# Semaphore totals for the FFN parameter loads and the weight folding in a two-phase conv + expert-FFN kernel

A Trainium2 kernel in raw Bass, reviewed for correctness before it was run.

## The reference

~~~python
import numpy as np
import jax
import jax.numpy as jnp
def _softmax(x, axis=-1):
    return jax.nn.softmax(x, axis=axis)
def _gelu(x):
    return jax.nn.gelu(x, approximate=True)
def _silu(x):
    return jax.nn.silu(x)
def _sigmoid(x):
    return jax.nn.sigmoid(x)
def _layernorm(x, axis=-1, eps=1e-05):
    m = jnp.mean(x, axis=axis, keepdims=True)
    v = jnp.var(x, axis=axis, keepdims=True)
    return (x - m) / jnp.sqrt(v + eps)
def _scatter_add(tgt, idx, src, axis=0):
    return tgt.at[idx].add(src)
def _segment_sum(src, seg, n):
    return jax.ops.segment_sum(src, seg, n)
kernel_name = 'mk_metaformer_d1_conv_nchw256_r4_a75307'
def setup_inputs(seed: int=0):
    np.random.seed(seed)
    _w = jnp.asarray
    def _rec_inputs():
        import jax
        import jax.numpy as jnp
        _gk = jax.random.key(seed)
        x = -0.0002091 + 1 * jax.random.normal(jax.random.fold_in(_gk, 1), (32, 64, 56, 56), jnp.float32)
        return x
    x = _rec_inputs()
    def _L0_conv_setup():
        import jax, jax.numpy as jnp
        import numpy as np
        K = 10.0
        T = 0.1
        BN_EPS = 1e-05
        @jax.custom_vjp
        def binary_quantize(x):
            return jnp.sign(x)
        def _bq_fwd(x):
            return (jnp.sign(x), x)
        def _bq_bwd(x, g):
            return (K * T * (1.0 - jnp.tanh(x * T) ** 2) * g,)
        binary_quantize.defvjp(_bq_fwd, _bq_bwd)
        def _convalg(x, weight, gamma, beta):
            co = weight.shape[0]
            wf = weight.reshape(co, -1)
            bw = weight - wf.mean(-1).reshape(co, 1, 1, 1)
            std = jnp.std(bw.reshape(co, -1), axis=-1, ddof=1).reshape(co, 1, 1, 1)
            bw = bw / std
            sw = jax.lax.stop_gradient(2.0 ** jnp.round(jnp.log2(jnp.abs(bw).reshape(co, -1).mean(-1)))).reshape(co, 1, 1, 1)
            bwq = binary_quantize(bw) * sw
            ba = binary_quantize(x)
            y = jax.lax.conv_general_dilated(ba, bwq, window_strides=(1, 1), padding=((1, 1), (1, 1)), dimension_numbers=('NCHW', 'OIHW', 'NCHW'))
            mean = y.mean(axis=(0, 2, 3), keepdims=True)
            var = y.var(axis=(0, 2, 3), keepdims=True)
            yn = (y - mean) * jax.lax.rsqrt(var + BN_EPS)
            yn = yn * gamma.reshape(1, -1, 1, 1) + beta.reshape(1, -1, 1, 1)
            return jnp.clip(yn, -1.0, 1.0)
        key = jax.random.key(seed)
        k1, k2 = jax.random.split(key, 2)
        return {'x': jax.random.normal(k1, (32, 64, 56, 56), dtype=jnp.float32), 'weight': jax.random.normal(k2, (64, 64, 3, 3), dtype=jnp.float32) * 0.05, 'gamma': jnp.ones((64,), dtype=jnp.float32), 'beta': jnp.zeros((64,), dtype=jnp.float32)}
    _L0_conv_all = _L0_conv_setup()
    _L0_conv_in = {k: v for k, v in _L0_conv_all.items() if k in ('weight', 'gamma', 'beta')}
    del _L0_conv_all
    def _L0_ffn_setup():
        import jax, jax.numpy as jnp
        import numpy as np
        BN_EPS = 0.001
        def _bn(h, g, b, m, v):
            return g * (h - m) * jax.lax.rsqrt(v + BN_EPS) + b
        key = jax.random.key(seed)
        ks = jax.random.split(key, 8)
        B, F, Df = (64, 16, 64)
        E, H, D = (8, 64, 64)
        s1 = 1.0 / np.sqrt(Df)
        s2 = 1.0 / np.sqrt(H)
        return {'x': jax.random.normal(ks[0], (B, F, Df), jnp.float32), 'Wr': jax.random.normal(ks[1], (Df, E), jnp.float32) * s1, 'br': jnp.zeros((E,), jnp.float32), 'W1': jax.random.normal(ks[2], (E, Df, H), jnp.float32) * s1, 'b1': jnp.zeros((E, H), jnp.float32), 'g1': jnp.ones((E, H), jnp.float32), 'be1': jnp.zeros((E, H), jnp.float32), 'm1': jnp.zeros((E, H), jnp.float32), 'v1': jnp.ones((E, H), jnp.float32), 'W2': jax.random.normal(ks[3], (E, H, H), jnp.float32) * s2, 'b2': jnp.zeros((E, H), jnp.float32), 'g2': jnp.ones((E, H), jnp.float32), 'be2': jnp.zeros((E, H), jnp.float32), 'm2': jnp.zeros((E, H), jnp.float32), 'v2': jnp.ones((E, H), jnp.float32), 'Wo': jax.random.normal(ks[4], (E, H, D), jnp.float32) * s2, 'bo': jnp.zeros((E, D), jnp.float32)}
    _L0_ffn_all = _L0_ffn_setup()
    _L0_ffn_in = {k: v for k, v in _L0_ffn_all.items() if k in ('Wr', 'br', 'W1', 'b1', 'g1', 'be1', 'm1', 'v1', 'W2', 'b2', 'g2', 'be2', 'm2', 'v2', 'Wo', 'bo')}
    del _L0_ffn_all
    return {'x': x, 'L0_conv_weight': _L0_conv_in['weight'], 'L0_conv_gamma': _L0_conv_in['gamma'], 'L0_conv_beta': _L0_conv_in['beta'], 'L0_ffn_Wr': _L0_ffn_in['Wr'], 'L0_ffn_br': _L0_ffn_in['br'], 'L0_ffn_W1': _L0_ffn_in['W1'], 'L0_ffn_b1': _L0_ffn_in['b1'], 'L0_ffn_g1': _L0_ffn_in['g1'], 'L0_ffn_be1': _L0_ffn_in['be1'], 'L0_ffn_m1': _L0_ffn_in['m1'], 'L0_ffn_v1': _L0_ffn_in['v1'], 'L0_ffn_W2': _L0_ffn_in['W2'], 'L0_ffn_b2': _L0_ffn_in['b2'], 'L0_ffn_g2': _L0_ffn_in['g2'], 'L0_ffn_be2': _L0_ffn_in['be2'], 'L0_ffn_m2': _L0_ffn_in['m2'], 'L0_ffn_v2': _L0_ffn_in['v2'], 'L0_ffn_Wo': _L0_ffn_in['Wo'], 'L0_ffn_bo': _L0_ffn_in['bo']}
def reference(x, L0_conv_weight, L0_conv_gamma, L0_conv_beta, L0_ffn_Wr, L0_ffn_br, L0_ffn_W1, L0_ffn_b1, L0_ffn_g1, L0_ffn_be1, L0_ffn_m1, L0_ffn_v1, L0_ffn_W2, L0_ffn_b2, L0_ffn_g2, L0_ffn_be2, L0_ffn_m2, L0_ffn_v2, L0_ffn_Wo, L0_ffn_bo):
    import jax
    import jax.numpy as jnp
    def _L0_conv_ref(x, weight, gamma, beta):
        import jax, jax.numpy as jnp
        import numpy as np
        K = 10.0
        T = 0.1
        BN_EPS = 1e-05
        @jax.custom_vjp
        def binary_quantize(x):
            return jnp.sign(x)
        def _bq_fwd(x):
            return (jnp.sign(x), x)
        def _bq_bwd(x, g):
            return (K * T * (1.0 - jnp.tanh(x * T) ** 2) * g,)
        binary_quantize.defvjp(_bq_fwd, _bq_bwd)
        def _convalg(x, weight, gamma, beta):
            co = weight.shape[0]
            wf = weight.reshape(co, -1)
            bw = weight - wf.mean(-1).reshape(co, 1, 1, 1)
            std = jnp.std(bw.reshape(co, -1), axis=-1, ddof=1).reshape(co, 1, 1, 1)
            bw = bw / std
            sw = jax.lax.stop_gradient(2.0 ** jnp.round(jnp.log2(jnp.abs(bw).reshape(co, -1).mean(-1)))).reshape(co, 1, 1, 1)
            bwq = binary_quantize(bw) * sw
            ba = binary_quantize(x)
            y = jax.lax.conv_general_dilated(ba, bwq, window_strides=(1, 1), padding=((1, 1), (1, 1)), dimension_numbers=('NCHW', 'OIHW', 'NCHW'))
            mean = y.mean(axis=(0, 2, 3), keepdims=True)
            var = y.var(axis=(0, 2, 3), keepdims=True)
            yn = (y - mean) * jax.lax.rsqrt(var + BN_EPS)
            yn = yn * gamma.reshape(1, -1, 1, 1) + beta.reshape(1, -1, 1, 1)
            return jnp.clip(yn, -1.0, 1.0)
        return _convalg(x, weight, gamma, beta)
    def _L0_ffn_ref(x, Wr, br, W1, b1, g1, be1, m1, v1, W2, b2, g2, be2, m2, v2, Wo, bo):
        import jax, jax.numpy as jnp
        import numpy as np
        BN_EPS = 0.001
        def _bn(h, g, b, m, v):
            return g * (h - m) * jax.lax.rsqrt(v + BN_EPS) + b
        feat = jnp.mean(x, axis=0)
        w = jax.nn.softmax(feat @ Wr + br, axis=-1)
        h = jnp.einsum('bfd,edh->bfeh', x, W1) + b1
        h = jax.nn.relu(_bn(h, g1, be1, m1, v1))
        h = jnp.einsum('bfeh,ehk->bfek', h, W2) + b2
        h = jax.nn.relu(_bn(h, g2, be2, m2, v2))
        y = jnp.einsum('bfeh,ehd->bfed', h, Wo) + bo
        return jnp.einsum('bfed,fe->bfd', y, w)
    def _gn(v, G=32, eps=1e-05):
        B_, C_, H_, W_ = v.shape
        g = v.reshape(B_, G, C_ // G, H_, W_)
        m = jnp.mean(g, axis=(2, 3, 4), keepdims=True)
        s = jnp.var(g, axis=(2, 3, 4), keepdims=True)
        return ((g - m) / jnp.sqrt(s + eps)).reshape(v.shape)
    def _ln_c(v, eps=1e-06):
        m = jnp.mean(v, axis=1, keepdims=True)
        s = jnp.var(v, axis=1, keepdims=True)
        return (v - m) / jnp.sqrt(s + eps)
    def _ln_t(v, eps=1e-05):
        m = jnp.mean(v, axis=-1, keepdims=True)
        s = jnp.var(v, axis=-1, keepdims=True)
        return (v - m) / jnp.sqrt(s + eps)
    def _to_tokens(v):
        B_, C_, H_, W_ = v.shape
        return v.reshape(B_, C_, H_ * W_).transpose(0, 2, 1)
    def _from_tokens(t, like):
        B_, C_, H_, W_ = like.shape
        return t.transpose(0, 2, 1).reshape(B_, C_, H_, W_)
    x = x + _L0_conv_ref(_ln_c(x), L0_conv_weight, L0_conv_gamma, L0_conv_beta)
    t = _to_tokens(x)
    t = t + _L0_ffn_ref(_ln_t(t), L0_ffn_Wr, L0_ffn_br, L0_ffn_W1, L0_ffn_b1, L0_ffn_g1, L0_ffn_be1, L0_ffn_m1, L0_ffn_v1, L0_ffn_W2, L0_ffn_b2, L0_ffn_g2, L0_ffn_be2, L0_ffn_m2, L0_ffn_v2, L0_ffn_Wo, L0_ffn_bo)
    x = _from_tokens(t, x)
    return x
_drawn_inputs = setup_inputs
def setup_inputs(seed=0):
    import zlib
    import numpy as np
    out = dict(_drawn_inputs(seed))
    spreads = {'L0_conv_gamma': (1.0, 0.2),
     'L0_conv_beta': (0.0, 0.1),
     'L0_ffn_br': (0.0, 0.329),
     'L0_ffn_b1': (0.0, 0.52),
     'L0_ffn_g1': (1.0, 0.2),
     'L0_ffn_be1': (0.0, 0.501),
     'L0_ffn_m1': (0.0, 0.542),
     'L0_ffn_v1': (1.0, 0.6),
     'L0_ffn_b2': (0.0, 0.38),
     'L0_ffn_g2': (1.0, 0.2),
     'L0_ffn_be2': (0.0, 0.42),
     'L0_ffn_m2': (0.0, 0.359),
     'L0_ffn_v2': (1.0, 0.6),
     'L0_ffn_bo': (0.0, 0.1)}
    factors = {}
    for name, (base, spread) in spreads.items():
        noise = np.random.default_rng([zlib.crc32(name.encode()), seed]).standard_normal(out[name].shape)
        drawn = base * np.exp(spread * noise) if base else spread * noise
        out[name] = jnp.asarray(drawn.astype(out[name].dtype))
    for name, factor in factors.items():
        out[name] = (out[name] * factor).astype(out[name].dtype)
    return out
~~~

## The kernel before

This version deadlocked:

~~~text
DeadlockException: Deadlock detected!
simulate(): machine quiescent with 36 timeline(s) still parked — deadlock:
  core 0 I-1067: parked on DeviceAcquire { device: Engine { engine: PE, component: WAIT_STAGE }, role: OTHER, parts: DeviceParts { mask: 65535, mode: 0 } }
  core 0 I-1067: parked on SemWait { wait: SyncWait { sync_type: semaphore, id: 118, ant_name: Some("a_signed"), wait_mode: sem_ge_imm, wait_value: Some(121), wait_reg: None }, receive_overhead_ns: 29 }
  core 0 I-1068: parked on DeviceAcquire { device: Engine { engine: PE, component: WAIT_STAGE }, role: OTHER, parts: DeviceParts { mask: 65535, mode: 0 } }
  core 0 I-1070: parked on DeviceAcquire { device: Engine { engine: PE, component: WAIT_STAGE }, role: OTHER, parts: DeviceParts { mask: 65535, mode: 0 } }
  core 0 I-1071: parked on DeviceAcquire { device: Engine { engine: PE, component: WAIT_STAGE }, role: OTHER, parts: DeviceParts { mask: 65535, mode: 0 } }
  core 0 I-1073: parked on DeviceAcquire { device: Engine { engine: PE, component: WAIT_STAGE }, role: OTHER, parts: DeviceParts { mask: 65535, mode: 0 } }
  core 0 I-1074: parked on DeviceAcquire { device: Engine { engine: PE, component: WAIT_STAGE }, role: OTHER, parts: DeviceParts { mask: 65535, mode: 0 } }
  core 0 I-1076: parked on DeviceAcquire { device: Engine { engine: PE, component: WAIT_STAGE }, role: OTHER, parts: DeviceParts { mask: 65535, mode: 0 } }
[cut]
~~~

Parts that the change does not touch are left out, as marked.

~~~python
from contextlib import ExitStack
import concourse.bass as bass
from concourse import mybir
F32 = mybir.dt.float32
F32R = mybir.dt.float32r
F16 = mybir.dt.float16
BF16 = mybir.dt.bfloat16
I32 = mybir.dt.int32
ALU = mybir.AluOpType
ACT = mybir.ActivationFunctionType
AX = mybir.AxisListType
P = 128
B, C, H, W = 32, 64, 56, 56
E = 8
PAIRS = E // 2
RP = H // 2
SLOTS = RP + 1
TAPS = 9
GA = 4
KG = RP // GA
XRING = 4
G = 4
BG = B // G
NG = BG * W
QUADS = E // 4
UNITS = G * QUADS
POINTS = 4
LN_EPS, BN1_EPS, BNF_EPS = 1e-5, 1e-5, 1e-3
EXP_MASK = 0x7F800000
SQRT2 = 2.0 ** 0.5
class Schedule:
    def __init__(self, t, x1, split, centre, xc, var, root, inv, spread, rb, norm, norm_by_vector, logits, softmax, exp,
                 gate, wb, wb_copy, const):
        self.t, self.x1, self.split, self.centre, self.xc = t, x1, split, centre, xc
        self.var, self.root, self.inv, self.spread, self.rb = var, root, inv, spread, rb
        self.norm, self.norm_by_vector = norm, norm_by_vector
        self.logits, self.softmax, self.exp, self.gate = logits, softmax, exp, gate
        self.wb, self.wb_copy, self.const = wb, wb_copy, const
def slot_group(i):
    return (0 if i == 0 else KG * i + 1), KG * (i + 1) + 1
def metaformer_kernel(nc, x, cw, gamma, beta, Wr, br, W1, b1, g1, be1, m1, v1, W2, b2, g2, be2, m2, v2, Wo, bo, out):
    with ExitStack() as ctx:
        def sb(name, shape, dt, to=ctx):
            return to.enter_context(nc.sbuf_tensor(name, shape, dt))
        def sem(name):
            return ctx.enter_context(nc.semaphore(name))
        XIN_OVER = -(-B // SLOTS)
        y = sb("y", [P, RP, B, W], F16)
        ident = sb("ident", [P, P], F32)
        ones64 = sb("ones64", [P, P], F32)
        centre = sb("centre", [P, P], F32R)
        var_ones = sb("var_ones", [P, 32], F32)
        spread = sb("spread", [P, P], F32R)
        low_rows = sb("low_rows", [P, 1], F32)
        low_pattern = sb("low_pattern", [P, G, 2], F32)
        halves = sb("halves", [P, P], F32)
        convw = sb("convw", [P, 3, 2, P], BF16)
        w1 = sb("w1", [P, E * C], F32)
        w2 = sb("w2", [P, PAIRS, C], F32)
        wo = sb("wo", [P, PAIRS, C], F32)
        wr = sb("wr", [P, 2, E], F32)
        brb = sb("brb", [W, 2, E], F32)
        bias = sb("bias", [P, 2, PAIRS], F32)
        negb2 = sb("negb2", [P, PAIRS], F32)
        expert_const = sb("expert_const", [2 * E, P], F32)
        bn = sb("bn", [P, 17], F32)
        SCALE, OFFSET, SW, OFFSET1 = bn[:, 0:1], bn[:, 1:2], bn[:, 2:3], bn[:, 16:17]
        gb = sb("gb", [P, 2], F32)
        fold = ExitStack()
        rows = sb("rows", [P, 4, E * C], F32, fold)
        cols = sb("cols", [P, 6, 2, PAIRS], F32, fold)
        wraw = sb("wraw", [P, E, C], F32, fold)
        w2raw = sb("w2raw", [P, PAIRS, C], F32, fold)
        c2sel = sb("c2sel", [P, PAIRS, 2, 2 * E], F32, fold)
        tmp = sb("tmp", [P, 2, E * C], F32, fold)
        low_tmp = sb("low_tmp", [P, P], F32, fold)
        fold.close()
        h = sb("h", [P, 2, 2, 2, NG], F32)
        v = sb("v", [P, 2, 2, 2, NG], F32)
        early = ExitStack()
        xa = sb("xa", [P, XRING, SLOTS, W], F32, early)
        xhi = sb("xhi", [P, 2, SLOTS, W], F32R, early)
        xlo = sb("xlo", [P, 2, SLOTS, W], F32R, early)
        sgn = sb("sgn", [P, 2, SLOTS, W + 2], BF16, early)
        stats = sb("stats", [P, B, GA, 6], F32, early)
        cwt = sb("cwt", [P, C, 3, 3], F32, early)
        cwa = sb("cwa", [P, C * TAPS], F32, early)
        cwsign = sb("cwsign", [C, 3, 5, C], BF16, early)
        identb = sb("identb", [C, C], BF16, early)
        early.close()
        xin = sb("xin", [P, B, W], F32)
        o = sb("o", [P, 2, B, W], F32)
        t = sb("t", [P, G, NG], F32)
        ph = sb("ph", [P, 2, NG], F32R)
        pl = sb("pl", [P, 2, NG], F32R)
        xc = sb("xc", [P, 2, G, NG], F32)
        rs = sb("rs", [P, NG], F32)
        sq = sb("sq", [P, NG], F32)
        rhi = sb("rhi", [P, NG], F32R)
        rparts = sb("rparts", [P, NG], F32R)
        feat4 = sb("feat4", [P, NG], F32)
        feat = sb("feat", [P, W], F32)
        gate = sb("gate", [W, 2, E], F32)
        gate_e = sb("gate_e", [W, 2, E], F32)
        gate_w = sb("gate_w", [P, 2, E], F32)
        gate_s = sb("gate_s", [W, 2, 2], F32)
        wT = sb("wT", [2 * E, W], F32)
        wb = sb("wb", [P, 2, PAIRS, 2, W], F32)
        gconst = sb("gconst", [P, 2, W], F32)
        ps = ctx.enter_context(nc.psum_tensor("ps", [P, 8, 512], F32))
        misc = ps[:, 7]
        s_cw = sem("s_cw")
        s_ffn = sem("s_ffn")
        s_w2 = sem("s_w2")
        s_const = sem("s_const")
        s_zero = sem("s_zero")
        s_dve = sem("s_dve")
        f_pool = sem("f_pool")
        f_act = sem("f_act")
        f_dve = sem("f_dve")
        s_act = sem("s_act")
        s_pe = sem("s_pe")
        s_xa = [sem(f"s_xa{i}") for i in range(XRING)]
        a_hi = sem("a_hi")
        a_split = sem("a_split")
        a_centred = sem("a_centred")
        a_signed = sem("a_signed")
        a_conv = sem("a_conv")
        a_kept = sem("a_kept")
        a_stats = sem("a_stats")
        d_bn = sem("d_bn")
        s_bn = sem("s_bn")
        x_loaded = sem("x_loaded")
        t_done = sem("t_done")
        x1_done = sem("x1_done")
        ph_done = sem("ph_done")
        pl_done = [sem(f"pl_done{g}") for g in range(G)]
        centre_done = sem("centre_done")
        xc_done = sem("xc_done")
        var_done = sem("var_done")
        root_steps = sem("root_steps")
        root_done = sem("root_done")
        rs_done = sem("rs_done")
        d_rs = sem("d_rs")
        rb_full = sem("rb_full")
        rb_done = [sem(f"rb_done{g}") for g in range(G)]
        u_done = [sem(f"u_done{g}") for g in range(G)]
        feat_done = sem("feat_done")
        logits_done = sem("logits_done")
        gate_sub = sem("gate_sub")
        gate_exp = sem("gate_exp")
        gate_done = sem("gate_done")
        wb_full = sem("wb_full")
        wb_done = sem("wb_done")
        g_full = sem("g_full")
        g_done = sem("g_done")
        x1g_done = sem("x1g_done")
        p_feat = sem("p_feat")
        d_gate = sem("d_gate")
        z1_full = [sem(f"z1_full{i}") for i in range(2)]
        h_done = [sem(f"h_done{i}") for i in range(2)]
        z2_full = [sem(f"z2_full{i}") for i in range(2)]
        v_done = [sem(f"v_done{i}") for i in range(2)]
        l2_free = sem("l2_free")
        l3_done = sem("l3_done")
        out_done = sem("out_done")
        stored = [[sem(f"stored{i}_{g}") for g in range(G)] for i in range(2)]
        RING2, RINGA, RINGS = 2, GA, 2 * GA
        x_pairs = x.rearrange("b c (k two) w -> b c k two w", two=2)
        N_CW, N_W2, N_FFN = 4, 3, 31
        FOLD_VAR = 3
        FOLD_ALL = 31
        HALVES = POINTS * UNITS
        STEADY = Schedule(
            t=(0, 1, 3, 6), x1=(2, 3, 5, 9),
            split=(3, 5, 7, 10), centre=(5, 7, 9, 12), xc=(5, 7, 9, 12),
            var=13, root=14, inv=15,
            spread=(19, 20, 21, 22), rb=(19, 20, 21, 22), norm=(20, 21, 22, 23), norm_by_vector=(),
            logits=27, softmax=27, exp=28, gate=28, wb=29, wb_copy=30, const=33)
        AHEAD = Schedule(
            t=(0, 0, 0, 0), x1=(0, 0, 0, 0),
            split=(1, 2, 3, 4), centre=(2, 3, 4, 5), xc=(2, 3, 4, 5),
            var=6, root=6, inv=7,
            spread=(8, 9, 10, 11), rb=(8, 9, 10, 11), norm=(8, 9, 10, 11), norm_by_vector=(0, 1, 2, 3),
            logits=13, softmax=13, exp=13, gate=14, wb=15, wb_copy=15, const=33)
        LAST_AHEAD = 15
        AT_CONST = (1, 1, 4, 6)
        def pair_banks(unit, step):
            at = (step % 2 if step < 3 else 2)
            return 2 * (at if at == 2 or unit % 2 == 0 else 1 - at)
        def groups_at(when, h):
            return [g for g in range(G) if when[g] == h]
        def x1_low(ops, eng, q, s, g):
            eng.wait_ge(ph_done, G * q + g + 1)
            ops.tensor_tensor(pl[:, g % 2, :], o[:, s, BG * g:BG * g + BG, :].rearrange("p b w -> p (b w)"),
                              ph[:, g % 2, :].bitcast(F32), ALU.subtract).then_inc(pl_done[g], 1)
        def body_of_chunks(eng, chunk):
            chunk(0, 0, 0, True, False)
            with eng.Fori(0, RP // 2 - 1) as j:
                chunk(2 * j + 1, 1, j, False, False)
                chunk(2 * j + 2, 0, j + 1, False, False)
            chunk(RP - 1, 1, RP // 2 - 1, False, True)
        def prep_point(prep, k, s, j, last, half):
            if not last:
                prep(STEADY, k + 1, 1 - s, j + s, half)
            prep(STEADY, k, s, j, half + HALVES)
        def body_of_images(eng, image, between=lambda: None):
            with eng.Fori(0, B // XRING - 1) as r:
                for i in range(XRING):
                    image(XRING * r + i, i, r, 0)
            between()
            for i in range(XRING):
                image(B - XRING + i, i, B // XRING - 1, XRING - 1 - i)
        with nc.Block() as block:
            @block.sync
            def _(sp):
                for s in stored[0] + stored[1]:
                    sp.sem_inc(s, 16)
                for h in range(2):
                    sp.dma_start(cwt[64 * h:64 * h + 64], cw).then_inc(s_cw, 16)
                    sp.dma_start(gb[64 * h:64 * h + 64, 0:1], gamma.rearrange("(c o) -> c o", o=1)).then_inc(s_cw, 16)
                def load_image(b, slot):
                    xb = x_pairs[b] if isinstance(b, int) else x_pairs[bass.ds(b, 1)].rearrange("o c k t w -> (o c) k t w")
                    sp.dma_start(xa[0:64, slot, 1:SLOTS, :], xb[:, :, 1, :]).then_inc(s_xa[slot], 16)
                    sp.dma_start(xa[64:128, slot, 0:RP, :], xb[:, :, 0, :]).then_inc(s_xa[slot], 16)
                sp.wait_ge(s_zero, 1)
                for b in range(XRING):
                    load_image(b, b)
                with sp.Fori(0, B // XRING - 1) as r:
                    for i in range(XRING):
                        sp.wait_ge(a_split, XRING * r + i + 1)
                        load_image(XRING * r + XRING + i, i)
                def load_chunk(q):
                    xq = x[:, :, bass.ds(2 * q, 2), :] if not isinstance(q, int) else x[:, :, 2 * q:2 * q + 2, :]
                    for h in range(2):
                        sp.dma_start(xin[64 * h:64 * h + 64], xq[:, :, h, :].rearrange("b c w -> c b w")).then_inc(x_loaded, 16)
                sp.wait_ge(a_split, B - XRING + XIN_OVER)
                load_chunk(0)
                sp.wait_ge(x1_done, G + RING2)
                load_chunk(1)
                def store(k, s, g):
                    images = slice(BG * g, BG * g + BG)
                    oq = out[images, :, bass.ds(2 * k, 2), :] if not isinstance(k, int) else out[images, :, 2 * k:2 * k + 2, :]
                    sp.wait_ge(out_done, G * k + g + 2)
                    for h in range(2):
                        sp.dma_start(oq[:, :, h, :].rearrange("b c w -> c b w"),
                                     o[64 * h:64 * h + 64, s, images]).then_inc(stored[s][g], 16)
                def chunk(k, s, loads):
                    store(k, s, 0)
                    if loads:
                        sp.wait_ge(x1_done, G * k + 2 * G + RING2)
                        load_chunk(k + 2)
                    for g in range(1, G):
                        store(k, s, g)
                with sp.Fori(0, RP // 2 - 1) as j:
                    for s in range(2):
                        chunk(2 * j + s, s, True)
                chunk(RP - 2, 0, False)
                chunk(RP - 1, 1, False)
                for s in stored[0] + stored[1]:
                    sp.wait_ge(s, 32 * (RP // 2) + 16)
            @block.gpsimd
            def _(pool):
                for s, n in ((x1_done, RING2), *((u, 1) for u in u_done), (feat_done, 1)):
                    pool.sem_inc(s, n)
                nc.gpsimd.memset(ident[:], 0.0).then_inc(s_const, 1)
                nc.gpsimd.memset(halves[:], 0.0).then_inc(s_const, 1)
                nc.gpsimd.memset(ones64[:], 0.0)
                nc.gpsimd.memset(var_ones[:], 0.0)
                nc.gpsimd.memset(low_pattern[:], 0.0)
                nc.gpsimd.memset(low_tmp[:], 0.0).then_inc(s_const, 1)
                pool.wait_ge(s_const, 3)
                nc.gpsimd.affine_select(out=ident[:], in_=ident[:], compare_op=ALU.not_equal, fill=1.0, base=0,
                                        pattern=[[-1, P]], channel_multiplier=1).then_inc(s_const, 1)
                for n, base in enumerate((0, C, -C)):
                    pool.wait_ge(s_const, 4 + n)
                    nc.gpsimd.affine_select(out=halves[:], in_=halves[:], compare_op=ALU.not_equal, fill=0.5, base=base,
                                            pattern=[[-1, P]], channel_multiplier=1).then_inc(s_const, 1)
                for h in range(2):
                    pool.wait_ge(s_const, 7 + h)
                    nc.gpsimd.memset(ones64[64 * h:64 * h + 64, 64 * h:64 * h + 64], 1.0 / C).then_inc(s_const, 1)
                for h in range(2):
                    pool.wait_ge(s_const, 9 + h)
                    nc.gpsimd.memset(var_ones[64 * h:64 * h + 64, h:h + 3:2], 1.0 / C).then_inc(s_const, 1)
                pool.wait_ge(s_const, 11)
                nc.gpsimd.affine_select(out=low_pattern[:], in_=low_pattern[:], compare_op=ALU.not_equal, fill=-1.0, base=-2,
                                        pattern=[[-32, G], [-1, 2]], channel_multiplier=1).then_inc(s_const, 1)
                for n in range(2 * G):
                    pool.wait_ge(s_const, 12 + n)
                    nc.gpsimd.affine_select(out=low_tmp[:].rearrange("p (h m) -> p h m", h=2), in_=low_tmp[:].rearrange("p (h m) -> p h m", h=2),
                                            compare_op=ALU.not_equal, fill=-0.5, base=-32 * (n // 2) - 2 * (n % 2),
                                            pattern=[[-1, 2], [0, C]], channel_multiplier=1).then_inc(s_const, 1)
                dma = pool.dma_start
                for i, vec in enumerate((g1, v1, g2, v2)):
                    dma(rows[:, i, :], vec.rearrange("(o e) h -> o (e h)", o=1).broadcast_to([P, E * C])).then_inc(s_ffn, 16)
                for i, vec in enumerate((g1, v1, b1, m1, be1)):
                    dma(cols[:, i, 0, :], vec.rearrange("(q two) h -> (two h) q", two=2), allow_slow_non_contiguous=True).then_inc(s_ffn, 16)
                for i, vec in enumerate((g2, v2, b2, m2, be2)):
                    for hi in range(2):
                        dma(cols[64 * hi:64 * hi + 64, i, 1, :], vec.rearrange("(t n) h -> t h n", t=2)[hi], allow_slow_non_contiguous=True).then_inc(s_ffn, 16)
                for hi in range(2):
                    dma(wraw[64 * hi:64 * hi + 64], W1.rearrange("e d h -> d e h")).then_inc(s_ffn, 16)
                    dma(wo[64 * hi:64 * hi + 64], Wo.rearrange("(t n) h c -> t h n c", t=2)[hi]).then_inc(s_ffn, 16)
                dma(gb[0:64, 1:2], beta.rearrange("(c o) -> c o", o=1)).then_inc(s_ffn, 16)
                dma(gb[64:128, 1:2], beta.rearrange("(c o) -> c o", o=1)).then_inc(s_ffn, 16)
                for hi in range(2):
                    dma(brb[:, hi, :], br.rearrange("(o e) -> o e", o=1).broadcast_to([W, E])).then_inc(s_ffn, 16)
                dma(w2raw[:], W2.rearrange("(q two) h k -> (two h) q k", two=2)).then_inc(s_w2, 16)
                pool.wait_ge(s_zero, 2)
                for hi in range(2):
                    dma(wr[64 * hi:64 * hi + 64, hi, :], Wr).then_inc(s_ffn, 16)
                    dma(expert_const[E * hi:E * hi + E, 64 * hi:64 * hi + 64], bo).then_inc(s_w2, 16)
                T = nc.gpsimd
                count = [0]
                def step(ins):
                    count[0] += 1
                    ins.then_inc(f_pool, 1)
                    pool.wait_ge(f_pool, count[0])
                def inverse_root(var, first):
                    step(T.tensor_tensor(var, var, first, ALU.mult))
                    step(T.tensor_tensor(var, var, first, ALU.mult))
                    step(T.tensor_scalar(var, var, -0.5, 1.5, ALU.mult, ALU.add))
                    step(T.tensor_tensor(first, first, var, ALU.mult))
                def row(i):
                    return rows[:, i, :]
                def col(i):
                    return cols[:, i].rearrange("p a q -> p (a q)")
                pool.wait_ge(s_ffn, 16 * N_FFN)
                step(T.tensor_scalar(row(1), row(1), BNF_EPS, None, ALU.add))
                step(T.tensor_scalar(row(3), row(3), BNF_EPS, None, ALU.add))
                step(T.tensor_scalar(col(1), col(1), BNF_EPS, None, ALU.add))
                step(T.tensor_tensor(col(2), col(2), col(3), ALU.subtract))
                step(T.tensor_scalar(wr[:], wr[:], 1.0 / B, None, ALU.mult))
                pool.wait_ge(f_act, 6)
                inverse_root(row(1), tmp[:, 0, :])
                step(T.tensor_tensor(row(0), row(0), tmp[:, 0, :], ALU.mult))
                step(T.tensor_tensor(w1[:], wraw[:].rearrange("p e h -> p (e h)"), row(0), ALU.mult))
                inverse_root(col(1), col(5))
                step(T.tensor_tensor(col(1), col(5), col(0), ALU.mult))
                step(T.tensor_tensor(col(2), col(2), col(1), ALU.mult))
                step(T.tensor_tensor(bias[:].rearrange("p a q -> p (a q)"), col(2), col(4), ALU.add))
                step(T.tensor_scalar(negb2[:], bias[:, 1, :], -1.0, None, ALU.mult))
                for n in range(PAIRS):
                    for hi in range(2):
                        half = slice(64 * hi, 64 * hi + 64)
                        e = PAIRS * hi + n
                        T.tensor_copy(c2sel[half, n].rearrange("p a e -> p (a e)")[:, e:e + 3 * E + 1:3 * E],
                                      bias[half, 1, n:n + 1].broadcast_to([C, 2])).then_inc(f_pool, 1)
                        count[0] += 1
                inverse_root(row(3), tmp[:, 1, :])
                step(T.tensor_tensor(row(2), row(2), tmp[:, 1, :], ALU.mult))
                pool.wait_ge(s_w2, 16 * N_W2)
                for hi in range(2):
                    half = slice(64 * hi, 64 * hi + 64)
                    T.tensor_tensor(w2[half], w2raw[half], row(2)[half].rearrange("p (q two k) -> p q two k", two=2, k=C)[:, :, hi, :],
                                    ALU.mult).then_inc(f_pool, 1)
                    count[0] += 1
                def norm(q, s, g):
                    pool.wait_ge(rb_done[g], q + 1)
                    nc.gpsimd.tensor_tensor(xc[:, s, g], xc[:, s, g], t[:, g], ALU.mult).then_inc(u_done[g], 1)
                FEAT_STEPS = 5
                def feature(q, s, g):
                    if g == 0:
                        return
                    pool.wait_ge(u_done[g], q + 2)
                    if g == 1:
                        pool.wait_ge(u_done[0], q + 2)
                        pool.wait_ge(logits_done, q + 1)
                    else:
                        pool.wait_ge(p_feat, FEAT_STEPS * q + g - 1)
                    nc.gpsimd.tensor_tensor(feat4[:], xc[:, s, 0] if g == 1 else feat4[:], xc[:, s, g], ALU.add).then_inc(p_feat, 1)
                    if g == G - 1:
# ... lines 373 to 399 left out
            def _(pe):
# ... lines 401 to 539 left out
                for p in range(AHEAD.logits):
                    prep(AHEAD, 0, 0, 0, p)
                pe.wait_ge(f_pool, FOLD_ALL)
                for a in range(2):
                    for n in range(PAIRS):
# ... lines 545 to 554 left out
            def _(act):
# ... lines 556 to 559 left out
                A = nc.scalar.activation
# ... lines 561 to 658 left out
            def _(dve):
                V = nc.vector
# ... lines 661 to 670 left out
                def step(ins):
                    count[0] += 1
                    ins.then_inc(s_dve, 1)
                    dve.wait_ge(s_dve, count[0])
                dve.wait_ge(s_cw, 16 * N_CW)
                dve.wait_ge(s_zero, 2)
                cflat = cwt[:].rearrange("p a b c -> p (a b c)")
# ... lines 678 to 766 left out
                GATE_STEPS, RS_STEPS = 4, 3
# ... lines 768 to 830 left out
_INS = ["x", "L0_conv_weight", "L0_conv_gamma", "L0_conv_beta", "L0_ffn_Wr", "L0_ffn_br", "L0_ffn_W1", "L0_ffn_b1",
        "L0_ffn_g1", "L0_ffn_be1", "L0_ffn_m1", "L0_ffn_v1", "L0_ffn_W2", "L0_ffn_b2", "L0_ffn_g2", "L0_ffn_be2",
        "L0_ffn_m2", "L0_ffn_v2", "L0_ffn_Wo", "L0_ffn_bo"]
def kernel(**inputs):
# ... lines 835 to 839 left out
    for name in _INS:
        a = _np.ascontiguousarray(inputs[name])
        arrays[f"in_{name}"] = a
        args.append(nc.dram_tensor(f"in_{name}", a.shape, mybir.dt.from_np(a.dtype), kind="ExternalInput").ap())
    args.append(nc.dram_tensor("out", (B, C, H, W), F32, kind="ExternalOutput").ap())
# ... lines 845 to 848 left out
~~~

## The change

The kernel runs a binarised convolution with batch norm over all images. It then streams row pairs through a gated eight-expert FFN whose batch norms GpSimd folds into the weights during the convolution. This edit sets the parameter-load total `N_FFN` and the folding total `FOLD_ALL` to the numbers of increments the GpSimd program issues. GpSimd then starts folding when its loads have landed, and TensorE starts the expert work when every folded tensor is finished.

~~~diff
--- before.py
+++ after.py
@@ -166,11 +166,11 @@
         out_done = sem("out_done")
         stored = [[sem(f"stored{i}_{g}") for g in range(G)] for i in range(2)]
         RING2, RINGA, RINGS = 2, GA, 2 * GA
         x_pairs = x.rearrange("b c (k two) w -> b c k two w", two=2)
-        N_CW, N_W2, N_FFN = 4, 3, 31
+        N_CW, N_W2, N_FFN = 4, 3, 29
         FOLD_VAR = 3
-        FOLD_ALL = 31
+        FOLD_ALL = 34
         HALVES = POINTS * UNITS
         STEADY = Schedule(
             t=(0, 1, 3, 6), x1=(2, 3, 5, 9),
             split=(3, 5, 7, 10), centre=(5, 7, 9, 12), xc=(5, 7, 9, 12),
~~~

## The check

The check is the build for the chip, then a run in the instruction-level simulator with its race detector on. The run must end, and the outputs must be finite and agree with the reference within bounds. The ways it can end:

A. it passes
B. a data race: two accesses to the same memory (SBUF, PSUM or DRAM) that nothing orders, a PSUM bank conflict among them
C. a semaphore race: a wait that different increments can meet, or an increment or clear that is not ordered with a wait and can change what the wait sees
D. deadlock or hang: instructions wait on each other for ever, whether the build finds the cycle, the simulator stops, or the run times out
E. NaN or inf turns up in an output or on the way
F. wrong values: finite, but they differ from the reference by more than the check allows
G. a read of memory that was never written or still holds another tile's data, or an access out of bounds
H. the build refuses the kernel: no space, an operand or instruction that the hardware rules do not allow, or a check of the builder such as low-precision accumulation
I. the chip stops the program with an error

## The review, before the run

Only two constants change, so the first job is to recount both semaphores. The second is to see what the new values release.

**`s_ffn` against `N_FFN = 29`.** The increments of 16 are:
- `rows`: 4.
- Layer-1 `cols`: 5.
- Layer-2 `cols`: 5 vectors times 2 halves, 10.
- `wraw` and `wo` in one loop over two halves: 4.
- `beta` into `gb`: 2.
- `brb`: 2.
- `wr`: 2.

The total is 29, so `pool.wait_ge(s_ffn, 16 * N_FFN)` asks for 464 and 464 arrive. The old value asked for 496, which never came. The wait is on the full total, so no partial DMA completion can satisfy it. `wr` goes out after `pool.wait_ge(s_zero, 2)`, and the convolution had already got far past that point in the earlier run.

**`s_w2` and `s_cw`.** `w2raw` plus two `expert_const` loads make 3, which equals `N_W2`. Two loads in each of two halves make 4, which equals `N_CW`.

**`f_pool` against `FOLD_ALL = 34`.**
- Three epsilon adds reach 3, which matches `FOLD_VAR`.
- The `col(2)` subtract and the `wr` scale reach 5.
- `inverse_root(row(1))` reaches 9, `row(0)` 10, `w1` 11.
- `inverse_root(col(1))` reaches 15, then `col(1)`, `col(2)`, `bias`, `negb2` reach 19.
- Eight `c2sel` copies reach 27.
- `inverse_root(row(3))` reaches 31, `row(2)` 32, and the two `w2` halves 34.

The old 31 would have released TensorE before `row(2)` and `w2` existed. The new value covers both. The unwaited `c2sel` and `w2` increments also bump `count`, so later `step` waits stay aligned.

**Does this explain the old hang?** With GpSimd parked, `f_pool` never reaches 3, and anything waiting for the folded variances stops. TensorE parked at `a_signed` 121, around image 30, fits a fold inserted through the `between()` hook after image 27. That placement is inferred from the hook, since the ScalarE body is not shown.

**Reused memory.** The `fold` tensors take about 16.5 KB under `h` and `v` (28 KB), and `early` begins beyond both. The last GpSimd reads of `rows`, `w2raw` and `bias` precede count 34. TensorE waits `pe.wait_ge(f_pool, FOLD_ALL)` before its visible weight loop, and `h` is written only after TensorE output. The `c2sel` matmuls, if they sit in that loop, precede layer 1 in TensorE order. `expert_const` loads are covered transitively through `s_w2`.

`xin` (7168 B) lies over two `xa` slots of 6496 B. The wait for `a_split` of 30 covers images 28 and 29, the last users of those slots.

**Layouts.**
- Layer 1 and `w2raw` use expert 2q+two. The layer-2 columns and `wo` use 4t+n.
- `e = PAIRS * hi + n` agrees with the latter.
- The `c2sel` slice hits e and e+24, which is (0, e) and (1, 8+e) in the 2 by 16 view. Its maximum is 31, in bounds.
- The `row(2)` slice picks expert 2q+hi, matching `w2raw`.

**Later counts.** `stored` ends at 16 + 14·32 = 464, equal to `32 * (RP // 2) + 16`. The `load_chunk(k + 2)` wait is G(k+2)+2, which matches two initial credits plus four groups per chunk. In `feature`, `p_feat` waits use five steps per chunk, with three adds visible.

**Build and numerics.** Allocation and instruction forms already passed the build. The Newton step in `inverse_root` is the right form for a reciprocal square root.

**Least trusted place.** The steady FFN phase has not run since the earlier hang, and most of its TensorE, ScalarE and VectorE code is not shown. Initial credits for `logits_done` and `out_done` cannot be checked there. The `f_act` total of 6 is also unseen, though it fits two operations for each of three variances.

Chances: A 0.62, B 0.09, C 0.03, D 0.10, E 0.02, F 0.09, G 0.03, H 0.01, I 0.01.

Forecast: A

## The result

The version failed with a data race.

~~~text
RaceCondition: Serialization hazard (Pool instruction with Q7 core 0 reading SBUF partitions 64-79 then Pool instruction with Q7 core 4 reading SBUF partitions 64-79): the earlier instruction is Pool instruction #87 and engine Pool is only synchronized with Pool instructions through #79 when the current instruction issues; two Q7 cores both reading, or both writing, the same 16 SBUF partitions at the same time can corrupt data and hang the Pool engine (seen on trn2 hardware). Make the Pool engine wait for the earlier instruction's completion before it issues the current one.
Earlier instruction:
I-489 :  PL TensorCopy out=[dt.float32@c2sel_set+8295:[[128, 64], [24, 2]]] in=[dt.float32@bias_set+519:[[8, 64], [0, 2]]]  update:S[f_pool]++1
Current instruction:
I-490 :  PL TensorTensor out=[dt.float32@rows_set+1536:[[2048, 128], [1, 512]]] in=[dt.float32@rows_set+1536:[[2048, 128], [1, 512]], dt.float32@tmp_set+512:[[1024, 128], [1, 512]]] op=AluOpType.mult  update:S[f_pool]++1
~~~

## The repair

A later version passed the same check. Against the failing version:

~~~diff
--- before.py
+++ after.py
@@ -338,29 +338,27 @@
                 inverse_root(col(1), col(5))
                 step(T.tensor_tensor(col(1), col(5), col(0), ALU.mult))
                 step(T.tensor_tensor(col(2), col(2), col(1), ALU.mult))
                 step(T.tensor_tensor(bias[:].rearrange("p a q -> p (a q)"), col(2), col(4), ALU.add))
                 step(T.tensor_scalar(negb2[:], bias[:, 1, :], -1.0, None, ALU.mult))
                 for n in range(PAIRS):
                     for hi in range(2):
                         half = slice(64 * hi, 64 * hi + 64)
                         e = PAIRS * hi + n
-                        T.tensor_copy(c2sel[half, n].rearrange("p a e -> p (a e)")[:, e:e + 3 * E + 1:3 * E],
-                                      bias[half, 1, n:n + 1].broadcast_to([C, 2])).then_inc(f_pool, 1)
-                        count[0] += 1
+                        step(T.tensor_copy(c2sel[half, n].rearrange("p a e -> p (a e)")[:, e:e + 3 * E + 1:3 * E],
+                                           bias[half, 1, n:n + 1].broadcast_to([C, 2])))
                 inverse_root(row(3), tmp[:, 1, :])
                 step(T.tensor_tensor(row(2), row(2), tmp[:, 1, :], ALU.mult))
                 pool.wait_ge(s_w2, 16 * N_W2)
                 for hi in range(2):
                     half = slice(64 * hi, 64 * hi + 64)
-                    T.tensor_tensor(w2[half], w2raw[half], row(2)[half].rearrange("p (q two k) -> p q two k", two=2, k=C)[:, :, hi, :],
-                                    ALU.mult).then_inc(f_pool, 1)
-                    count[0] += 1
+                    step(T.tensor_tensor(w2[half], w2raw[half],
+                                         row(2)[half].rearrange("p (q two k) -> p q two k", two=2, k=C)[:, :, hi, :], ALU.mult))
                 def norm(q, s, g):
                     pool.wait_ge(rb_done[g], q + 1)
                     nc.gpsimd.tensor_tensor(xc[:, s, g], xc[:, s, g], t[:, g], ALU.mult).then_inc(u_done[g], 1)
                 FEAT_STEPS = 5
                 def feature(q, s, g):
                     if g == 0:
                         return
                     pool.wait_ge(u_done[g], q + 2)
                     if g == 1:
~~~

## Which parts matter

Each of these was run through the same check:

- only the part of the repair at lines 347 to 349 (from `T.tensor_copy(c2sel[half, n].rearrange("p a e -> p (a e)")[:, e:e + 3 `) of the failing version: failed with a data race, as before
- only the part of the repair at lines 355 to 357 (from `T.tensor_tensor(w2[half], w2raw[half], row(2)[half].rearrange("p (q tw`) of the failing version: failed with a data race, as before

## Why

The two new constants are not the fault. The repair leaves `N_FFN = 29` and `FOLD_ALL = 34` alone and passes. The faulty lines were already present. In the old version GpSimd asked `s_ffn` for 16·31 = 496 while the printed loads give 464, so the fold was never reached. The corrected total lets it run.

The first site is the `c2sel` loop. Each `T.tensor_copy(c2sel[half, n]...` increments `f_pool` and bumps `count[0]`, but nothing waits. The eight copies are followed by `inverse_root(row(3), tmp[:, 1, :])`. Its first `step` issues the multiply and only then runs `pool.wait_ge(f_pool, count[0])`. That wait comes one instruction too late.

The message fits these lines number by number:
- I-489 writes `c2sel` at 8295 = 64·128 + 3·32 + 7, so n = 3, hi = 1 and e = 7. It is the last copy.
- It reads `bias` at 519 = 64·8 + 4 + 3, the same trip.
- It is Pool instruction #87, and Pool is synchronised through #79. The eight copies are #80 to #87, so #79 is the waited `negb2` step.

The copy covers 64 partitions starting at 64, and the message puts core 0 on 64-79. The multiply covers all 128 partitions, and there core 4 has 64-79. Two different cores may therefore read the same 16 partitions at once. The two instructions share no bytes: one uses `bias` and `c2sel`, the other `rows` and `tmp`. This is a conflict between cores over partitions, not a missed data dependence. Successive copies do not clash under this numbering, since the same cores serve the same half each time.

The second site is the `w2` loop. Its hi = 1 half also starts at partition 64 and GpSimd does not wait on it. GpSimd's `norm` and `feature` work on whole tiles and wait on `rb_done`, `u_done`, `logits_done` or `p_feat`. None of these waits is on `f_pool`. The one printed wait for the end of the fold is TensorE's `pe.wait_ge(f_pool, FOLD_ALL)`, which stands after the first `AHEAD` steps, so no printed line shows that GpSimd's first instruction after the fold comes behind it.

The repair wraps both calls in `step`, so GpSimd waits for each half's completion before it issues the next instruction. The total stays 34. This cures the overlap, because the later instruction cannot issue until the earlier one has finished.

The two partial runs show that neither wrap alone is enough. With only the `c2sel` wrap, or only the `w2` wrap, the check still failed with a data race. No message from those runs is printed, so which instruction meets the second `w2` half is inferred.

A wait is probably needed only after the last copy of each loop, such as `pool.wait_ge(f_pool, count[0])` after it. Not run.

## On a chip

Harm on a chip is possible: the tool message says that two Q7 cores reading, or writing, the same 16 partitions at once can corrupt data and hang the Pool engine, "seen on trn2 hardware". The Trainium skill's "GPSIMD Engine Reference" supports the overlap in time, since it says a core starts the next Pool instruction as soon as its own share is done. Its partition map gives core k partitions 16k to 16k+15, which would put core 4 on 64-79 both times, so the numbering from the start partition rests on the tool message alone. No chip run of this kernel is shown.

## The review in hindsight

The recount of both constants was right, and the repair keeps them. The review stopped too soon at this sentence, which is true as far as it goes: "The unwaited `c2sel` and `w2` increments also bump `count`, so later `step` waits stay aligned." It found both unwaited places of the fold, but treated them only as arithmetic. It did not question whether consecutive GpSimd instructions without a wait are harmless when they share no bytes and the final count is right.

The printed code was enough to doubt that. `half` at hi = 1 starts at partition 64. The next instruction, in `inverse_root(row(3), ...)`, covers 128 partitions, and `step` waits only after issuing it. The constant section showed the contrast: the half-partition memsets of `ones64` and `var_ones` each come after a `pool.wait_ge(s_const, ...)`, and another wait follows before `low_pattern`. The Trainium skill also says that consecutive Pool instructions are not a barrier between cores.

The review gave B 0.09 and spent its distrust on the steady FFN phase, while the reported pair stood in the fold it had just counted.

## What to carry to other kernels

When a count fix lets a stalled engine go on, review every instruction it will now run for the first time, not only the totals. On GpSimd, look for two instructions that start at different partitions, in either order and not only next to each other, with no wait for the first one's completion between them. Different cores may then work on the same partitions even when the tensors are unrelated. A helper that waits after its own instruction does not protect that instruction from unwaited ones before it, and every such place needs its own check: here mending one of the two loops was not enough.
